# A change to a kernel

A Trainium2 kernel in raw Bass. Each change is traced through the code before it is run; then its result is given, and at the end why.

## The inputs

From the reference program:

~~~python
kernel_name = 'mk_recurrent_d4_jaxref_r8_28fdd6'
~~~

The reference program's inputs, by name, type and shape:

~~~text
L0_attn_x: float32 [4, 512, 128]
L0_attn_W_in: float32 [384, 128]
L0_attn_conv_w: float32 [192, 4]
L0_attn_conv_b: float32 [192]
L0_attn_W_gates: float32 [384, 192]
L0_attn_b_gates: float32 [384]
L0_attn_forget_base: float32 [192]
L0_attn_W_out: float32 [128, 192]
L0_ffn_weight: float32 [128, 128]
L0_ffn_disha: float32 [64, 128]
L1_attn_ln1_w: float32 [2, 128]
L1_attn_ln2_w: float32 [2, 128]
L1_attn_x_maa: float32 [2, 128]
L1_attn_w_maa: float32 [2, 128]
L1_attn_k_maa: float32 [2, 128]
L1_attn_v_maa: float32 [2, 128]
L1_attn_r_maa: float32 [2, 128]
L1_attn_g_maa: float32 [2, 128]
L1_attn_tm_w1: float32 [2, 128, 160]
L1_attn_tm_w2: float32 [2, 5, 32, 128]
L1_attn_td_w1: float32 [2, 128, 64]
L1_attn_td_w2: float32 [2, 64, 128]
L1_attn_time_decay: float32 [2, 2, 64]
L1_attn_time_first: float32 [2, 2, 64]
L1_attn_Wr: float32 [2, 128, 128]
L1_attn_Wk: float32 [2, 128, 128]
L1_attn_Wv: float32 [2, 128, 128]
L1_attn_Wo: float32 [2, 128, 128]
L1_attn_Wg: float32 [2, 128, 128]
L1_attn_gn_w: float32 [2, 128]
L1_attn_gn_b: float32 [2, 128]
L1_attn_ck_maa: float32 [2, 128]
L1_attn_cr_maa: float32 [2, 128]
L1_attn_cWk: float32 [2, 128, 384]
L1_attn_cWv: float32 [2, 384, 128]
L1_attn_cWr: float32 [2, 128, 128]
L1_attn_ln_out_w: float32 [128]
L1_ffn_Wqkv: float32 [6, 128, 3072]
L1_ffn_q_scale: float32 [6, 64]
L1_ffn_k_scale: float32 [6, 64]
L1_ffn_Wo: float32 [6, 1024, 128]
L1_ffn_ln_g: float32 [6, 128]
L1_ffn_ln_b: float32 [6, 128]
L1_ffn_W1: float32 [6, 128, 682]
L1_ffn_b1: float32 [6, 682]
L1_ffn_W2: float32 [6, 341, 128]
L1_ffn_b2: float32 [6, 128]
L2_attn_Wq: float32 [128, 128]
L2_attn_bq: float32 [128]
L2_attn_Wk: float32 [128, 128]
L2_attn_bk: float32 [128]
L2_attn_Wv: float32 [128, 128]
L2_attn_bv: float32 [128]
L2_attn_Wo: float32 [128, 128]
L2_attn_bo: float32 [128]
L2_ffn_gate_weight: float32 [16, 128]
L2_ffn_e_bias: float32 [16]
L2_ffn_gate_proj: float32 [16, 64, 128]
L2_ffn_up_proj: float32 [16, 64, 128]
L2_ffn_down_proj: float32 [16, 128, 64]
L3_attn_Wkqv: float32 [4, 128, 384]
L3_attn_Wm1: float32 [4, 128, 256]
L3_attn_bm1: float32 [4, 256]
L3_attn_Wm2: float32 [4, 128, 128]
L3_attn_bm2: float32 [4, 128]
L3_attn_gn_g: float32 [4, 128]
L3_attn_gn_b: float32 [4, 128]
L3_attn_Wf1: float32 [4, 128, 256]
L3_attn_bf1: float32 [4, 256]
L3_attn_Wf2: float32 [4, 256, 128]
L3_attn_bf2: float32 [4, 128]
L3_attn_ln_g: float32 [4, 128]
L3_attn_ln_b: float32 [4, 128]
L3_ffn_router_prob: float32 [4, 256, 4]
L3_ffn_norm_w: float32 [128]
L3_ffn_norm_b: float32 [128]
L3_ffn_q_w: float32 [128, 128]
L3_ffn_q_b: float32 [128]
L3_ffn_k_w: float32 [128, 128]
L3_ffn_k_b: float32 [128]
L3_ffn_v_w: float32 [128, 128]
L3_ffn_v_b: float32 [128]
L3_ffn_o_w: float32 [128, 128]
L3_ffn_o_b: float32 [128]
~~~

## The kernel

This version passes the check below. Parts that the changes do not touch are left out, as marked.

~~~python
from contextlib import ExitStack, contextmanager
import numpy as np
import concourse.bass as bass
from concourse import mybir
F32 = mybir.dt.float32
ALU = mybir.AluOpType
ACT = mybir.ActivationFunctionType
AX = mybir.AxisListType
P = 128
BATCH = 4
SEQ = 512
TOK = BATCH * SEQ
# ... lines 13 to 22 left out
HC = 96
# ... lines 24 to 26 left out
RAISED = 1
# ... lines 28 to 53 left out
def layer_norm(nc, m, src, dst, gamma=None, beta=None, tag="ln", mean=None, refine=True):
    ps, cen, sq, step = m.psum, m.slab(NSLAB - 1), m.slab(NSLAB - 2), m.slab(NSLAB - 3)
    mean = m.mean if mean is None else mean
    with phase(nc, f"{tag}_mean {tag}_centred {tag}_squared {tag}_var {tag}_std {tag}_own {tag}_normed") as (
# ... lines 58 to 66 left out
        def _(act):
# ... lines 68 to 70 left out
            for b in range(BATCH):
                act.wait_ge(var_ready, b + 1)
                nc.scalar.activation(sq[:, cols(b)], ps[:, 4 + b, :], ACT.Sqrt, bias=m.tiny[:, 0:1]).then_inc(std_ready, 1)
            if beta is not None:
                for b in range(BATCH):
                    act.wait_ge(normed, b + 1)
                    nc.scalar.activation(dst[:, cols(b)], cen[:, cols(b)], ACT.Identity, bias=beta)
# ... lines 78 to 114 left out
        self.slabs = ctx.enter_context(nc.sbuf_tensor("slabs", [P, NSLAB * TOK], F32))
# ... lines 116 to 126 left out
    def slab(self, i, n=1):
        return self.slabs[:, i * TOK:(i + n) * TOK]
# ... lines 129 to 135 left out
def block0(nc, m, ins, x):
# ... lines 137 to 144 left out
    ps = m.psum
# ... lines 146 to 202 left out
    with phase(nc, "gates_product gates_done rate_exp rate_ready rate_step alpha_ready alpha_sq beta_ready state_step") as (
# ... lines 204 to 215 left out
        def _(act):
# ... lines 217 to 219 left out
            for k in range(2):
                dst, bias = (forget, "b_forget") if k == 0 else (inp, "b_inp")
                for n, (c, b) in enumerate(units):
# ... lines 223 to 225 left out
                    nc.scalar.activation(dst[0:HC, c, cols(b)], ps[0:HC, n, :], ACT.Tanh, scale=0.5,
                                         bias=halved[0:HC, 2 * k + c:2 * k + c + 1]).then_inc(gates_done, 1)
            for n, (c, b) in enumerate(units):
                act.wait_ge(gates_done, n + 1)
                nc.scalar.activation(forget[0:HC, c, cols(b)], forget[0:HC, c, cols(b)], ACT.Tanh,
                                     scale=rate[0:HC, c:c + 1], bias=rate[0:HC, c:c + 1]).then_inc(alpha_ready, 1)
            for n, (c, b) in enumerate(units):
                act.wait_ge(alpha_sq, n + 1)
                nc.scalar.activation(beta[0:HC, c, cols(b)], beta[0:HC, c, cols(b)], ACT.Sqrt,
                                     bias=m.tiny[0:HC, 1:2]).then_inc(beta_ready, 1)
# ... lines 236 to 299 left out
def local_transformer(nc, m, ins, xn, g_out):
# ... lines 301 to 323 left out
    with nc.Fori(0, 6) as layer:
        with phase(nc, "layer_loaded tables_scaled") as (block, layer_loaded, tables_scaled):
# ... lines 326 to 329 left out
            def _(act):
                act.wait_ge(layer_loaded, 16)
                for k in range(4):
                    nc.scalar.activation(scaled[:, k, :], tables[:, k, :], ACT.Copy, scale=w("scales", k, 1))
# ... lines 334 to 341 left out
def local_attention(nc, m, w, tables, hA, hB):
    ps = m.psum
# ... lines 344 to 347 left out
    probs = [m.slab(16)[:, 512 * n:512 * n + 512].rearrange("p (h k) -> p h k", h=2) for n in range(2)]
# ... lines 349 to 354 left out
    scores = [m.slab(19)[:, 1024 + 320 * n:1344 + 320 * n].rearrange("p (h k) -> p h k", h=2) for n in range(2)]
# ... lines 356 to 373 left out
    with phase(nc, "ones_ready xs_ready mask_ready qk_product squared norm2_product norm_ready inv_ready rope_product "
                   "qk_ready v_product v_copied score_product masked negmax_ready exp_done "
# ... lines 376 to 378 left out
            qk_ready, v_product, v_copied, score_product, masked, negmax_ready, exp_done,
            pT_ready, pT_copied, pv_done, ctx_copied, ctxT_ready, ctxT_copied, out_product, resid_done, step, recip_step, dve_passed):
        @block.gpsimd
        def _(pool):
            def tile(b, t2, parity, g):
# ... lines 384 to 386 left out
                for side, (half, start) in enumerate(((slice(0, 64), 1), (slice(64, P), 0))):
                    nc.gpsimd.tensor_copy(xs[parity][half, :], hA[half, bass.ds(b, 1), bass.ds(t0 + start, P)]
                                          .rearrange("p o t -> p (o t)")).then_inc(xs_ready, 1)
                    pool.wait_ge(xs_ready, 2 * g + side + 1 + RAISED)
# ... lines 391 to 410 left out
        def _(pe):
            def tile(b, t2, parity, g):
# ... lines 413 to 439 left out
                def score(n):
                    pe.wait_ge(qk_ready, PAIRS * g + n + 1 + RAISED)
                    if n == 0:
                        pe.wait_ge(rope_product, 4 * g + 4 + RAISED)
                    if n == 1:
                        pe.wait_ge(norm_ready, 2 * g + 2 + RAISED)
                    if n >= 2:
                        pe.wait_ge(masked, PAIRS * g + n - 1 + RAISED)
                    for h in range(2):
                        r = slice(64 * h, 64 * h + 64)
                        q = qk[parity][r, n, 0, :]
                        nc.tensor.matmul(S(n, h)[:, 0:REACH], q, qk[1 - parity][r, n, 1, P - REACH:P], start=True, stop=True)
                        last = nc.tensor.matmul(S(n, h)[:, REACH:160], q, qk[parity][r, n, 1, :], start=True, stop=True)
                    last.then_inc(score_product, 1)
                def turn(n):
                    pe.wait_ge(exp_done, PAIRS * g + n + 1 + RAISED)
                    if n == 0:
                        pe.wait_ge(v_copied, g + 1 + RAISED)
                    if n >= 2:
                        pe.wait_ge(pT_copied, PAIRS * g + n - 1 + RAISED)
                    for h in range(2):
                        for k in range(2):
                            last = nc.tensor.transpose(PT(n)[:, h, k, :], probs[n % 2][:, h, k * P:k * P + P], m.ident)
                    last.then_inc(pT_ready, 1)
# ... lines 464 to 478 left out
                for n in range(PAIRS + 2):
                    if n < PAIRS:
                        score(n)
                    if 1 <= n <= PAIRS:
                        turn(n - 1)
# ... lines 484 to 496 left out
        def _(act):
            def tile(b, t2, parity, g):
# ... lines 499 to 506 left out
                def copy_turned(n):
                    act.wait_ge(pT_ready, PAIRS * g + n + 1 + RAISED)
                    if n >= 2:
                        act.wait_ge(pv_done, PAIRS * g + n - 1 + RAISED)
                    nc.scalar.activation(probsT[n % 2], PT(n), ACT.Copy).then_inc(pT_copied, 1)
                square(0)
                act.wait_ge(v_product, g + 1 + RAISED)
                nc.scalar.activation(v[parity][:, :, 0:64], V, ACT.Copy).then_inc(v_copied, 1)
# ... lines 515 to 517 left out
                for n in range(PAIRS + 1):
                    if n < PAIRS:
# ... lines 520 to 522 left out
                        for h in range(2):
                            last = nc.scalar.activation(probs[n % 2][:, h, 96:256], scores[n % 2][:, h, :], ACT.Exp,
                                                        scale=8.0, bias=small[n % 2][:, 2 + h:3 + h])
                        last.then_inc(exp_done, 1)
                    if n >= 1:
                        copy_turned(n - 1)
                act.wait_ge(ctxT_ready, g + 1 + RAISED)
                nc.scalar.activation(contextT, CT, ACT.Copy).then_inc(ctxT_copied, 1)
            tiles(act, tile)
        @block.vector
        def _(dve):
            def tile(b, t2, parity, g):
                t0 = t2 * 256 + parity * P
                dve.wait_ge(pv_done, PAIRS * g + RAISED)
                def rope(j):
                    dve.wait_ge(squared, 2 * g + j + 1 + RAISED)
                    dve.wait_ge(qk_ready, PAIRS * g + RAISED)
                    for k, out in ((0, qk[parity][:, 4 * j:4 * j + 4, :, :]), (1, rotated[j])):
                        for side in range(2):
                            table = tables[:, 2 * side + k:2 * side + k + 1, bass.ds(t0, P)].broadcast_to([P, 4, P])
                            last = nc.vector.tensor_tensor(out[:, :, side, :], QK[:, :, 2 * side + k, :], table, ALU.mult)
# ... lines 544 to 551 left out
                def mask(n):
                    dve.wait_ge(score_product, PAIRS * g + n + 1 + RAISED)
                    if n >= 2:
                        dve.wait_ge(exp_done, PAIRS * g + n - 1 + RAISED)
# ... lines 556 to 558 left out
                    for h in range(2):
                        last = nc.vector.tensor_tensor_reduce(scores[n % 2][:, h, :], S(n, h),
# ... lines 561 to 604 left out
def gated_feed_forward(nc, m, w, x, resid, out):
    ps = m.psum
# ... lines 607 to 609 left out
    with phase(nc, "up_product gelu_done hidden_ready down_product down_added") as (
# ... lines 611 to 633 left out
        def _(act):
            for n, (b, c) in enumerate(units):
# ... lines 636 to 639 left out
                nc.scalar.activation(gates[0:rows, n % 4, :], ps[0:rows, 2 * (n % 3) + 1, :], ACT.Gelu,
                                     bias=w("b_up", 3 + c, 1, rows)).then_inc(gelu_done, 1)
# ... lines 642 to 698 left out
def token_mix(nc, m, w, y, sx, mixes, mix_last, outs):
    ps = m.psum
# ... lines 701 to 725 left out
    with phase(nc, "shift_product scaled mixed_ready projected done low_product low_done decay_product decay_exp decay_tanh decay_step") as (
# ... lines 727 to 788 left out
        def _(act):
            for n, (f, b) in enumerate(units):
                act.wait_ge(projected, n + 1)
                func = [ACT.Tanh, ACT.Copy, ACT.Copy, ACT.Tanh, ACT.Tanh][f]
# ... lines 793 to 796 left out
            for b in range(BATCH):
                act.wait_ge(decay_product, b + 1)
                nc.scalar.activation(decay[:, cols(b)], ps[:, b, :], ACT.Exp, bias=w("time_decay")).then_inc(decay_exp, 1)
# ... lines 800 to 802 left out
def state_scan(nc, m, w, ins, decay, k, v, r, out):
    ps = m.psum
# ... lines 805 to 815 left out
    with phase(nc, "zeroed selected spread_product fed_ready state_ready read_ready gathered "
# ... lines 817 to 820 left out
        def _(act):
            with act.Fori(0, JOBS // 2) as jj:
                for p in range(2):
# ... lines 824 to 826 left out
                    nc.scalar.activation(pick[p].rearrange("p (h j) -> p h j", h=2), src, ACT.Copy).then_inc(selected, 1)
                    nc.scalar.activation(gather[p], spread[:, bass.ds(63 - j, P)], ACT.Copy).then_inc(selected, 1)
# ... lines 829 to 896 left out
    ps = m.psum
    with phase(nc, "gated wo_product") as (block, gated, wo_product):
        @block.gpsimd
        def _(pool):
            for b in range(BATCH):
                nc.gpsimd.tensor_tensor(out[:, cols(b)], out[:, cols(b)], gate[:, cols(b)], ALU.mult).then_inc(gated, 1)
        @block.tensor
        def _(pe):
            for b in range(BATCH):
                pe.wait_ge(gated, b + 1)
                nc.tensor.matmul(ps[:, b, :], w("Wo"), out[:, cols(b)], start=True, stop=True).then_inc(wo_product, 1)
        @block.vector
        def _(dve):
            for b in range(BATCH):
                dve.wait_ge(wo_product, b + 1)
                nc.vector.scalar_tensor_tensor(out=h[:, cols(b)], in0=ps[:, b, :], scalar=0.5, in1=h[:, cols(b)],
                                               op0=ALU.mult, op1=ALU.add)
def channel_mix(nc, m, w, y, sx, h):
    ps = m.psum
    kx, rx, sig = m.slab(6), m.slab(7), m.slab(8)
    hidden = [m.slab(9 + c) for c in range(3)]
    with phase(nc, "kx_ready rx_ready key_product relu_done hidden_ready receptance_product sig_ready value_product own") as (
            block, kx_ready, rx_ready, key_product, relu_done, hidden_ready, receptance_product, sig_ready, value_product, own):
        @block.vector
        def _(dve):
            for x, maa, ready in ((kx, "ck_maa", kx_ready), (rx, "cr_maa", rx_ready)):
                for b in range(BATCH):
                    nc.vector.scalar_tensor_tensor(out=x[:, cols(b)], in0=sx[:, cols(b)], scalar=w(maa),
                                                   in1=y[:, cols(b)], op0=ALU.mult, op1=ALU.add).then_inc(ready, 1)
            link = Chain(dve, own)
            for b in range(BATCH):
                dve.wait_ge(value_product, b + 1)
                dve.wait_ge(sig_ready, b + 1)
                link(nc.vector.scalar_tensor_tensor(out=sig[:, cols(b)], in0=sig[:, cols(b)], scalar=1.0, in1=ps[:, 6 + b % 2, :],
                                                    op0=ALU.add, op1=ALU.mult))
                link(nc.vector.scalar_tensor_tensor(out=h[:, cols(b)], in0=sig[:, cols(b)], scalar=0.5, in1=h[:, cols(b)],
                                                    op0=ALU.mult, op1=ALU.add))
        @block.tensor
        def _(pe):
            def value(b):
                pe.wait_ge(hidden_ready, 3 * b + 3)
                if b >= 2:
                    pe.wait_ge(own, 2 * (b - 1))
                for c in range(3):
                    last = nc.tensor.matmul(ps[:, 6 + b % 2, :], w("cWv", c * P, P), hidden[c][:, cols(b)],
                                            start=(c == 0), stop=(c == 2))
                last.then_inc(value_product, 1)
            for b in range(BATCH):
                pe.wait_ge(kx_ready, b + 1)
                for c in range(3):
                    n = 3 * b + c
                    if n >= 4:
                        pe.wait_ge(relu_done, n - 3)
                    nc.tensor.matmul(ps[:, n % 4, :], w("cWk", c * P, P), kx[:, cols(b)], start=True, stop=True).then_inc(key_product, 1)
            for b in range(BATCH):
                pe.wait_ge(rx_ready, b + 1)
                if b >= 2:
                    pe.wait_ge(sig_ready, b - 1)
                nc.tensor.matmul(ps[:, 4 + b % 2, :], w("cWr"), rx[:, cols(b)], start=True, stop=True).then_inc(receptance_product, 1)
            for b in range(BATCH):
                value(b)
        @block.scalar
        def _(act):
            for n in range(12):
                b, c = n // 3, n % 3
                act.wait_ge(key_product, n + 1)
                nc.scalar.activation(hidden[c][:, cols(b)], ps[:, n % 4, :], ACT.Relu).then_inc(relu_done, 1)
                act.wait_ge(relu_done, n + 1)
                nc.scalar.activation(hidden[c][:, cols(b)], hidden[c][:, cols(b)], ACT.Square).then_inc(hidden_ready, 1)
            for b in range(BATCH):
                act.wait_ge(receptance_product, b + 1)
                nc.scalar.activation(sig[:, cols(b)], ps[:, 4 + b % 2, :], ACT.Tanh, scale=0.5).then_inc(sig_ready, 1)
TOPK = 31
A_PARTS = [("q2", 4 * P), ("k2", 4 * P), ("v2", P), ("o2", P), ("v_row2", P), ("bq2", 4), ("bk2", 4), ("bo2", 1)]
def full_attention(nc, m, xn, out, weights, heads, scale, top, mask=None):
    ps = m.psum
    w = weights
    dh, groups = P // heads, heads // 4
    keys = m.slab(6)[:, 0:groups * SEQ].rearrange("p (g t) -> p g t", g=groups)
    v = m.slab(7)[:, 0:4 * heads * (dh + 1)].rearrange("p (t h d) -> p t h d", t=4, h=heads)
    xb = m.slab(8)[:, 0:SEQ]
    q = m.slab(8)[:, SEQ:SEQ + groups * P].rearrange("p (g t) -> p g t", g=groups)
    ctx = m.slab(8)[:, 1024:1024 + P]
# ... lines 980 to 986 stand in the diff
    kept = [m.slab(12)[:, 512 * n:512 * n + 512] for n in range(2)]
    probsT = [m.slab(13)[:, 512 * n:512 * n + 512].rearrange("p (k q) -> p k q", k=4) for n in range(2)]
    CTX = ps[:, 6, 0:heads * (dh + 1)].rearrange("p (h d) -> p h d", h=heads)
    with nc.Fori(0, BATCH) as batch:
        with phase(nc, "x_staged key_product keys_done value_product ones_set") as (
                block, x_staged, key_product, keys_done, value_product, ones_set):
            @block.vector
            def _(dve):
                nc.vector.tensor_copy(xb, xn[:, bass.ds(batch * SEQ, SEQ)]).then_inc(x_staged, 1)
                nc.vector.memset(v[:, :, :, dh:dh + 1], 1.0)
                for t in range(4):
                    dve.wait_ge(value_product, t + 1)
                    nc.vector.tensor_copy(v[:, t, :, 0:dh], ps[:, 4 + t, 0:P].rearrange("p (h d) -> p h d", h=heads))
            @block.tensor
            def _(pe):
                pe.wait_ge(x_staged, 1)
                for c in range(groups):
                    nc.tensor.matmul(ps[:, c, :], w["k"](c), xb, start=True, stop=True).then_inc(key_product, 1)
                for t in range(4):
                    nc.tensor.matmul(ps[:, 4 + t, 0:P], xb[:, t * P:t * P + P], w["v"], start=True, stop=False)
                    nc.tensor.matmul(ps[:, 4 + t, 0:P], m.ones_row, w["v_row"],
                                     start=False, stop=True).then_inc(value_product, 1)
            @block.scalar
            def _(act):
                for c in range(groups):
                    act.wait_ge(key_product, c + 1)
                    nc.scalar.activation(keys[:, c, :], ps[:, c, :], ACT.Identity, bias=w["bk"](c))
        with phase(nc, "q_product q_ready score_product scores_copied picked negmax_ready exp_done kept_ready probs_ready "
                       "pT_ready pT_copied pv_done ctx_ready ctxT_product ctxT_copied out_product out_done top_step norm_step "
                       "dve_passed pool_passed", raised=True) as (
                block, q_product, q_ready, score_product, scores_copied, picked, negmax_ready, exp_done, kept_ready, probs_ready,
                pT_ready, pT_copied, pv_done, ctx_ready, ctxT_product, ctxT_copied, out_product, out_done, top_step, norm_step,
                dve_passed, pool_passed):
            @block.tensor
            def _(pe):
                with pe.Fori(0, 4) as t:
                    u0 = t * heads
                    pe.wait_ge(out_done, t + RAISED)
                    for c in range(groups):
                        last = nc.tensor.matmul(ps[:, 7, c * P:c * P + P], w["q"](c), xn[:, bass.ds(batch * SEQ + t * P, P)],
                                                start=True, stop=True)
                    last.then_inc(q_product, 1)
                    pe.wait_ge(q_ready, groups * (t + 1) + RAISED)
                    def score(n):
                        if n < 4:
                            pe.wait_ge(scores_copied, u0 + RAISED)
                        else:
                            pe.wait_ge(scores_copied, u0 + n - 3 + RAISED)
                        rows = slice(32 * (n % 4), 32 * (n % 4) + dh)
                        nc.tensor.matmul(ps[:, n % 4, :], q[rows, n // 4, :], keys[rows, n // 4, :],
                                         start=True, stop=True).then_inc(score_product, 1)
                    def turn(n):
                        pe.wait_ge(probs_ready, u0 + n + 1 + RAISED)
                        if n >= 2:
                            pe.wait_ge(pT_copied, u0 + n - 1 + RAISED)
                        for k in range(4):
                            last = nc.tensor.transpose(ps[:, 4 + n % 2, k * P:k * P + P], probs[n % 4][:, k * P:k * P + P], m.ident)
                        last.then_inc(pT_ready, 1)
                    def weigh(n):
                        pe.wait_ge(pT_copied, u0 + n + 1 + RAISED)
                        for k in range(4):
                            last = nc.tensor.matmul(CTX[:, n, :], probsT[n % 2][:, k, :], v[:, k, n, :], start=(k == 0), stop=(k == 3))
                        last.then_inc(pv_done, 1)
# ... lines 1050 to 1059 stand in the diff
                    nc.tensor.transpose(ps[:, 7, 0:P], ctx, m.ident).then_inc(ctxT_product, 1)
                    pe.wait_ge(ctxT_copied, t + 1 + RAISED)
                    nc.tensor.matmul(ps[:, 7, 0:P], w["o"], ctxT, start=True, stop=True).then_inc(out_product, 1)
            @block.scalar
            def _(act):
                with act.Fori(0, 4) as t:
                    u0 = t * heads
                    def copy_turned(n):
                        act.wait_ge(pT_ready, u0 + n + 1 + RAISED)
                        if n >= 2:
                            act.wait_ge(pv_done, u0 + n - 1 + RAISED)
                        nc.scalar.activation(probsT[n % 2], ps[:, 4 + n % 2, :].rearrange("p (k q) -> p k q", k=4),
# ... lines 1072 to 1101 stand in the diff
            @block.vector
            def _(dve):
                with dve.Fori(0, 4) as t:
                    u0 = t * heads
                    dve.wait_ge(q_product, t + 1 + RAISED)
                    for c in range(groups):
                        nc.vector.tensor_scalar(q[:, c, :], ps[:, 7, c * P:c * P + P], w["bq"](c), None, ALU.add).then_inc(q_ready, 1)
                    steps = 7 if top else 1
                    for n in range(0, heads, 2):
# ... lines 1111 to 1120 stand in the diff
                                    hold(dve, dve_passed)
                                if k % 2 == 0:
                                    nc.vector.max(eight, wk if k else s).then_inc(top_step, 1)
                                else:
                                    nc.vector.match_replace(out=wk, in_to_replace=eight, in_values=s if k == 1 else wk,
                                                            imm_value=MASKED).then_inc(top_step, 1)
                        for side in range(2):
                            mx = tops[(n + side) % 4]
                            dve.wait_ge(top_step, (u0 + n) * steps + 2 * steps - 1 + side + RAISED)
                            nc.vector.tensor_scalar(mx[:, 32:33], mx[:, 0:1], -scale, None, ALU.mult).then_inc(negmax_ready, 1)
                    dve.wait_ge(pv_done, u0 + heads + RAISED)
                    dve.wait_ge(ctxT_product, t + RAISED)
                    link = Chain(dve, norm_step, t + RAISED)
                    link(nc.vector.reciprocal(inv, CTX[:, :, dh]))
                    nc.vector.tensor_tensor(ctx.rearrange("p (h d) -> p h d", h=heads), CTX[:, :, 0:dh],
                                            inv.rearrange("p (h o) -> p h o", o=1).broadcast_to([P, heads, dh]),
                                            ALU.mult).then_inc(ctx_ready, 1)
                    if mask is not None:
                        dve.wait_ge(ctxT_product, t + 1 + RAISED)
                        nc.vector.tensor_tensor(ctxT, ps[:, 7, 0:P], mask[:, bass.ds(t * P, P)], ALU.mult).then_inc(ctxT_copied, 1)
                    dve.wait_ge(out_product, t + 1 + RAISED)
                    o = out[:, bass.ds(batch * SEQ + t * P, P)]
                    if mask is None:
                        nc.vector.tensor_scalar(o, ps[:, 7, 0:P], w["bo"], None, ALU.add).then_inc(out_done, 1)
                    else:
                        nc.vector.scalar_tensor_tensor(out=o, in0=ps[:, 7, 0:P], scalar=w["bo"], in1=mask[:, bass.ds(t * P, P)],
                                                       op0=ALU.add, op1=ALU.mult).then_inc(out_done, 1)
            if top:
                @block.gpsimd
                def _(pool):
                    with pool.Fori(0, 4) as t:
                        u0 = t * heads
# ... lines 1153 to 1159 stand in the diff
                            nc.gpsimd.tensor_tensor(probs[n % 4], probs[n % 4], kept[n % 2], ALU.mult).then_inc(probs_ready, 1)
EXPERTS, GROUPS, PICKED_GROUPS, PICKED = 16, 4, 2, 4
M_PARTS = [("router", EXPERTS), ("gate", 8 * P), ("up", 8 * P), ("down", 8 * P), ("rows", 8 * P), ("e_bias", TOK // P * EXPERTS)]
def experts(nc, m, w, xn, g_out):
    ps = m.psum
    tiles, n = TOK // P, TOK // P * EXPERTS
    area = m.slab(6)
    sc, choice, cmp, rank, other = (area[:, 256 * i:256 * i + 256].rearrange("p (t e) -> p t e", e=EXPERTS) for i in range(5))
    pair, gsum, grank, gcmp = (area[:, 1280 + 64 * i:1344 + 64 * i].rearrange("p (t g) -> p t g", g=GROUPS) for i in range(4))
    denom = area[:, 1600:1616]
    combineT = m.slab(7)
    with phase(nc, "logits_ready sig_ready route_step turned combineT_done") as (
            block, logits_ready, sig_ready, route_step, turned, combineT_done):
        @block.tensor
        def _(pe):
            for t in range(tiles):
                last = nc.tensor.matmul(ps[:, 0, t * EXPERTS:t * EXPERTS + EXPERTS], xn[:, t * P:t * P + P], w("router"),
                                        start=True, stop=True)
            last.then_inc(logits_ready, 1)
            pe.wait_ge(turned, 1)
            for t in range(tiles):
                last = nc.tensor.transpose(ps[0:EXPERTS, 4 + t // 4, (t % 4) * P:(t % 4) * P + P], choice[:, t, :], m.ident)
            last.then_inc(turned, 1)
        @block.scalar
        def _(act):
            act.wait_ge(logits_ready, 1)
            nc.scalar.activation(sc, ps[:, 0, 0:n].rearrange("p (t e) -> p t e", e=EXPERTS), ACT.Sigmoid).then_inc(sig_ready, 1)
            act.wait_ge(turned, 2)
            for b in range(BATCH):
                nc.scalar.activation(combineT[0:EXPERTS, cols(b)], ps[0:EXPERTS, 4 + b, :], ACT.Copy)
        @block.vector
        def _(dve):
            link = Chain(dve, route_step)
            v = nc.vector
            dve.wait_ge(sig_ready, 1)
            link(v.tensor_tensor(choice, sc, w("e_bias").rearrange("p (t e) -> p t e", e=EXPERTS), ALU.add))
            c4 = choice.rearrange("p t (g k) -> p t g k", k=4)
            pairs = [(i, j) for i in range(4) for j in range(i + 1, 4)]
            for q, (i, j) in enumerate(pairs):
                dst = gsum if q == 0 else pair
                link(v.tensor_tensor(dst, c4[:, :, :, i], c4[:, :, :, j], ALU.add))
                if q:
                    link(v.tensor_tensor(gsum, gsum, pair, ALU.max))
            link(v.memset(grank, 0.0))
            rank_before(link, v, grank, gsum, gcmp, GROUPS)
            link(v.tensor_scalar(gcmp, grank, PICKED_GROUPS - 0.5, None, ALU.is_lt))
            mask = gcmp.rearrange("p t (g o) -> p t g o", o=1).broadcast_to([P, tiles, GROUPS, 4])
            link(v.tensor_tensor(other.rearrange("p t (g k) -> p t g k", k=4), c4, mask, ALU.mult))
            link(v.memset(rank, 0.0))
            rank_before(link, v, rank, other, cmp, EXPERTS)
            link(v.tensor_scalar(cmp, rank, PICKED - 0.5, None, ALU.is_lt))
            link(v.tensor_tensor(sc, sc, cmp, ALU.mult))
            link(v.reduce_sum(denom, sc, axis=AX.X))
            link(v.tensor_scalar(denom, denom, 1e-20, None, ALU.add))
            link(v.reciprocal(denom, denom))
            link(v.tensor_tensor(choice, sc, denom.rearrange("p (t o) -> p t o", o=1).broadcast_to([P, tiles, EXPERTS]), ALU.mult))
            v.memset(area[:, 1700:1701], 0.0).then_inc(turned, 1)
    acts = [m.slab(8)[:, 512 * i:512 * i + 512] for i in range(4)]
    units = [(b, c) for b in range(BATCH) for c in range(8)]
    with phase(nc, "expert_product silu_done act_step act_ready down_product down_copied") as (
            block, expert_product, silu_done, act_step, act_ready, down_product, down_copied):
        @block.tensor
        def _(pe):
            def down(n):
                b, c = units[n]
                pe.wait_ge(act_ready, n + 1)
                if b >= 2 and c == 0:
                    pe.wait_ge(down_copied, b - 1)
                last = nc.tensor.matmul(ps[:, 6 + b % 2, :], w("down", c * P, P), acts[n % 4], start=(c == 0), stop=(c == 7))
                last.then_inc(down_product, 1)
            for n, (b, c) in enumerate(units):
                if n >= 2:
                    pe.wait_ge(act_ready, n - 1)
                bank = 3 * (n % 2)
                nc.tensor.matmul(ps[:, bank, :], w("gate", c * P, P), xn[:, cols(b)], start=True, stop=True)
                nc.tensor.matmul(ps[:, bank + 1, :], w("up", c * P, P), xn[:, cols(b)], start=True, stop=True)
                nc.tensor.matmul(ps[:, bank + 2, :], w("rows", c * P, P)[0:EXPERTS, :], combineT[0:EXPERTS, cols(b)],
                                 start=True, stop=True).then_inc(expert_product, 1)
                if n >= 1:
                    down(n - 1)
# ... lines 1240 to 1315 left out
def retention(nc, m, w, falloff, h, r, batch):
    ps = m.psum
    hb, k, q = (m.slab(6)[:, 512 * i:512 * i + 512] for i in range(3))
    v = m.slab(7)[:, 0:512].rearrange("p (t d) -> p t d", t=4)
    kept = [m.slab(8)[:, 512 * n:512 * n + 512] for n in range(4)]
    keptT = [m.slab(9)[:, 512 * n:512 * n + 512].rearrange("p (k q) -> p k q", k=4) for n in range(4)]
    sums = m.slab(7)[:, 512:544]
    with phase(nc, "h_staged qk_product qk_done v_product v_done score_product decayed denom_ready divided "
# ... lines 1324 to 1327 left out
        def _(pe):
# ... lines 1329 to 1339 left out
            for t in range(4):
                pe.wait_ge(divided, t + 1)
                for c in range(t + 1):
                    last = nc.tensor.transpose(ps[:, t, c * P:c * P + P], kept[t][:, c * P:c * P + P], m.ident)
# ... lines 1344 to 1349 left out
        def copy_turned(act, t):
            act.wait_ge(turned, t + 1)
            nc.scalar.activation(keptT[t][:, 0:t + 1, :], ps[:, t, 0:(t + 1) * P].rearrange("p (k q) -> p k q", q=P),
                                 ACT.Copy).then_inc(turned_copied, 1)
        @block.scalar
        def _(act):
            nc.scalar.activation(hb, h[:, bass.ds(batch * SEQ, SEQ)], ACT.Copy).then_inc(h_staged, 1)
            for i, dst in enumerate((k, q)):
                act.wait_ge(qk_product, i + 1)
                nc.scalar.activation(dst, ps[:, i, :], ACT.Copy).then_inc(qk_done, 1)
            act.wait_ge(v_product, 1)
            nc.scalar.activation(v, ps[:, 2, :].rearrange("p (t d) -> p t d", t=4), ACT.Copy).then_inc(v_done, 1)
            for t in range(4):
                n = (t + 1) * P
                act.wait_ge(denom_ready, t + 1)
                nc.scalar.activation(kept[t][:, 0:n], kept[t][:, 0:n], ACT.Copy, scale=sums[:, 8 * t + 2:8 * t + 3]).then_inc(divided, 1)
                if t >= 1:
                    copy_turned(act, t - 1)
            copy_turned(act, 3)
        @block.vector
        def _(dve):
            link = Chain(dve, denom_step)
            for t in range(4):
# ... lines 1373 to 1375 left out
                link(nc.vector.tensor_tensor_reduce(kept[t][:, 0:n], ps[:, 4 + t, 0:n], falloff[:, t, 0:n], 1.0, 0.0,
# ... lines 1377 to 1384 left out
def retention_feed_forward(nc, m, w, r, h):
    ps = m.psum
# ... lines 1387 to 1389 left out
    with phase(nc, "m1_product silu_done a_ready m2_product m2_done sum_product centred squared square_product std_ready "
# ... lines 1391 to 1406 left out
        def _(act):
            for b in range(BATCH):
                act.wait_ge(m1_product, b + 1)
                nc.scalar.activation(a[:, cols(b)], ps[:, 2 * b + 1, :], ACT.Silu, bias=w("bm1", 1, 1)).then_inc(silu_done, 1)
            for b in range(BATCH):
                act.wait_ge(m2_product, b + 1)
                nc.scalar.activation(y[:, cols(b)], ps[:, 2 * b, :], ACT.Identity, bias=w("bm2"),
# ... lines 1414 to 1419 left out
            nc.scalar.activation(stats[:, 16:16 + BATCH], ps[:, 3, 0:BATCH], ACT.Sqrt, scale=1.0 / SEQ,
                                 bias=m.tiny[:, 0:1]).then_inc(std_ready, 1)
            for b in range(BATCH):
                act.wait_ge(scale_ready, 1)
                nc.scalar.activation(y[:, cols(b)], y[:, cols(b)], ACT.Identity, bias=w("gn_b"),
# ... lines 1425 to 1444 left out
    with phase(nc, "f1_product gelu_done f2_product") as (block, f1_product, gelu_done, f2_product):
# ... lines 1446 to 1456 left out
        def _(act):
            for n, (b, c) in enumerate(units):
                act.wait_ge(f1_product, n + 1)
                nc.scalar.activation(hidden[c][:, cols(b)], ps[:, n % 4, :], ACT.Gelu, bias=w("bf1", c, 1)).then_inc(gelu_done, 1)
# ... lines 1461 to 1553 left out
def local_layer(i, n):
    inner = HEADS1 * HD1
    turn = (np.arange(inner).reshape(HEADS1, 2, HD1 // 2)[:, ::-1]).reshape(-1)
    wq, wk, wv = (i["L1_ffn_Wqkv"][n][:, c * inner:(c + 1) * inner] for c in range(3))
    qk = np.stack([a.reshape(P, 8, P) for a in (wq, wq[:, turn], wk, wk[:, turn])], 2).reshape(P, -1)
    qs, ks, half = i["L1_ffn_q_scale"][n], i["L1_ffn_k_scale"][n], turn[:HD1]
# ... lines 1560 to 1587 left out
def spread_heads(a, heads):
    out = np.zeros((a.shape[0], heads, 32), a.dtype)
    out[:, :, :P // heads] = a.reshape(-1, heads, P // heads)
# ... lines 1591 to 1655 left out
~~~

## The check

Each version is built for the chip and then run in the instruction-level simulator with its race detector on. The run must end, and the outputs must be finite and agree with the reference within bounds. A version can fail by a data race, a semaphore race, a deadlock, NaN or inf, wrong values, a read of memory that it has not written, or a refusal by the build. The simulator fills memory that was never written with NaN and refuses most reads of bytes that still belong to an earlier tile. The race detector takes semaphore waits and drains, with what follows from them, as order. Queue order serves between TensorE's matmuls and transposes, except in the row-tile case below; on another engine it does not order a compute instruction's write after an earlier compute instruction's read, whatever the distance. It also counts as data races, when nothing orders them, two engines on one PSUM bank and 32-partition quadrant, reads included; two matmuls from different row tiles of one tiling mode into one bank and quadrant; and two Pool instructions in which different Q7 cores both read or both write the same 16 partitions, the cores being counted from each operand's start partition. A wait on an engine's compute instruction covers its earlier compute instructions. Most reads of SBUF or PSUM bytes last written under another tensor's name are refused, padding included.

## Change 1, to the kernel above

~~~diff
--- before.py
+++ after.py
@@ -980,7 +980,7 @@
     ctxT = m.slab(8)[:, 1152:1280]
     inv = m.slab(8)[:, 1280:1280 + heads]
     final = m.slab(8)[:, 1408:1408 + P]
-    scores = [m.slab(9)[:, 512 * n:512 * n + 512] for n in range(4)]
+    scores = [m.slab(9 + 5 * (n // 4))[:, 512 * (n % 4):512 * (n % 4) + 512] for n in range(8)]
     work = [m.slab(10)[:, 512 * n:512 * n + 512] for n in range(2)]
     tops = [m.slab(8)[:, 1536 + 40 * n:1576 + 40 * n] for n in range(4)]
     probs = [m.slab(11)[:, 512 * n:512 * n + 512] for n in range(4)]
@@ -1050,10 +1050,11 @@
                     for n in range(4):
                         score(n)
                     for n in range(0, heads, 2):
-                        for side in range(2):
-                            if n + 4 < heads:
-                                score(n + 4 + side)
-                            turn(n + side)
+                        turn(n)
+                        turn(n + 1)
+                        if n % 4 == 0 and n + 4 < heads:
+                            for ahead in range(4):
+                                score(n + 4 + ahead)
                         weigh(n)
                         weigh(n + 1)
                     pe.wait_ge(ctx_ready, t + 1 + RAISED)
@@ -1072,30 +1073,31 @@
                                              ACT.Copy).then_inc(pT_copied, 1)
                     def copy_scores(n):
                         act.wait_ge(score_product, u0 + n + 1 + RAISED)
-                        if n >= 4:
-                            act.wait_ge(kept_ready if top else probs_ready, u0 + n - 3 + RAISED)
+                        if n >= 8:
+                            act.wait_ge(kept_ready if top else probs_ready, u0 + n - 7 + RAISED)
                             if top:
-                                act.wait_ge(exp_done, u0 + n - 3 + RAISED)
-                        nc.scalar.activation(scores[n % 4], ps[:, n % 4, :], ACT.Copy).then_inc(scores_copied, 1)
+                                act.wait_ge(exp_done, u0 + n - 7 + RAISED)
+                        nc.scalar.activation(scores[n % 8], ps[:, n % 4, :], ACT.Copy).then_inc(scores_copied, 1)
                     def exponential(n):
                         act.wait_ge(negmax_ready, u0 + n + 1 + RAISED)
                         if n >= 4:
                             act.wait_ge(pT_ready, u0 + n - 3 + RAISED)
                         if top:
-                            nc.scalar.activation(probs[n % 4], scores[n % 4], ACT.Exp, bias=tops[n % 4][:, 32:33],
+                            nc.scalar.activation(probs[n % 4], scores[n % 8], ACT.Exp, bias=tops[n % 4][:, 32:33],
                                                  scale=scale).then_inc(exp_done, 1)
                         else:
-                            nc.scalar.activation(probs[n % 4], scores[n % 4], ACT.Exp, bias=tops[n % 4][:, 32:33],
+                            nc.scalar.activation(probs[n % 4], scores[n % 8], ACT.Exp, bias=tops[n % 4][:, 32:33],
                                                  scale=scale).then_inc(probs_ready, 1)
                     for n in range(4):
                         copy_scores(n)
                     for n in range(0, heads, 2):
                         exponential(n)
                         exponential(n + 1)
-                        for side in range(2):
-                            if n + 4 < heads:
-                                copy_scores(n + 4 + side)
-                            copy_turned(n + side)
+                        copy_turned(n)
+                        copy_turned(n + 1)
+                        if n % 4 == 0 and n + 4 < heads:
+                            for ahead in range(4):
+                                copy_scores(n + 4 + ahead)
                     act.wait_ge(ctxT_product, t + 1 + RAISED)
                     if mask is None:
                         nc.scalar.activation(ctxT, ps[:, 7, 0:P], ACT.Copy).then_inc(ctxT_copied, 1)
@@ -1111,10 +1113,12 @@
                         dve.wait_ge(scores_copied, u0 + n + 2 + RAISED)
                         if n >= 4:
                             dve.wait_ge(exp_done if top else probs_ready, u0 + n - 2 + RAISED)
+                            if top:
+                                dve.wait_ge(kept_ready, u0 + n - 2 + RAISED)
                         hold(dve, dve_passed)
                         for k in range(steps):
                             for side in range(2):
-                                mx, s, wk = tops[(n + side) % 4], scores[(n + side) % 4], work[side]
+                                mx, s, wk = tops[(n + side) % 4], scores[(n + side) % 8], work[side]
                                 eight = mx[:, 8 * (k // 2):8 * (k // 2) + 8]
                                 if k:
                                     dve.wait_ge(top_step, (u0 + n) * steps + 2 * k - 1 + side + RAISED)
@@ -1153,7 +1157,7 @@
                         for n in range(heads):
                             pool.wait_ge(negmax_ready, u0 + n + 1 + RAISED)
                             hold(pool, pool_passed)
-                            nc.gpsimd.tensor_scalar(kept[n % 2], scores[n % 4], tops[n % 4][:, TOPK - 1:TOPK], None,
+                            nc.gpsimd.tensor_scalar(kept[n % 2], scores[n % 8], tops[n % 4][:, TOPK - 1:TOPK], None,
                                                     ALU.is_ge).then_inc(kept_ready, 1)
                             pool.wait_ge(kept_ready, u0 + n + 1 + RAISED)
                             pool.wait_ge(exp_done, u0 + n + 1 + RAISED)
~~~

### Trace

1. The hunks, in order.
- Hunk 1: `scores` grows from 4 to 8 tiles. Tiles 0-3 stay in slab 9, and 4-7 go to slab 14, columns 0-2047.
- Hunk 2 (PE): `turn(n)`, `turn(n+1)`, then when `n % 4 == 0` four `score` calls (banks 0-3), then two `weigh` calls.
- Hunk 3 (ACT): the copy wait moves from n-3 to n-7 on `kept_ready`/`exp_done` or `probs_ready`. Indices become `n % 8`, and the copies are batched by four after two `copy_turned`.
- Hunk 4 (DVE): a new `kept_ready` wait at n-2 when `top`, and scores index `% 8`.
- Hunk 5 (Pool): `kept` reads `scores[n % 8]`.

2. Sizes. `9 + 5 * (n // 4)` gives 9 for n=0..3 and 14 for n=4..7. `512 * (n % 4)` tops out at 1536+512 = 2048 = TOK, so each tile stays in its slab. Slab 19 is used in `local_attention`, so slab 14 exists, inside the same tensor `slabs`. The name is unchanged and there is no new allocation.

3. Does slab 14 overlap something live? Printed neighbours are keys 6, v 7, xb/q/ctx/tops 8, work 10, probs 11, kept 12 and probsT 13. None is 14. `xn`, `out`, `mask` and the weights come from call sites that are left out. Nothing printed puts them at 14, so this stays an unseen line and is not a finding.

4. Head count. `A_PARTS` gives q2 4*P columns, so groups = 4 and heads = 16 there. Fewer heads (8 or 4) may also occur. Schedule for 16: PE does score 0-3; n=0: turn 0,1, score 4-7, weigh 0,1; n=2: turn 2,3, weigh 2,3; n=4: turn 4,5, score 8-11, weigh 4,5; n=8: turn 8,9, score 12-15. At n=12, 16 < 16 is false. Every score 0..15 is issued exactly once. For heads=8, n=0 issues 4-7 and n=4 issues none; for heads=4 only 0-3 exist.

5. ACT issues copies 0-3; n=0: exp 0,1, turned 0,1, copies 4-7; n=2: exp 2,3, turned 2,3; n=4: exp 4,5, turned 4,5, copies 8-11; n=8: copies 12-15. The order of copies matches the order of scores, so `scores_copied` counts stay index+1.

6. Can PE and ACT block each other, first trips (u0=0, RAISED left off)? Score 4-7 wait `scores_copied` 1..4, supplied by the initial copies. Copies 4-7 wait `score_product` 5..8. PE reaches those after turn 1, which waits `probs_ready` 2, from Pool with exp 1 done. ACT `copy_turned(0)`, `(1)` wait only `pT_ready` 1 and 2. PE weigh 0 then waits `pT_copied` 1, already on its way. No cycle there.

7. Group n=2: turn 2 waits `pT_copied` 1 and turn 3 waits 2, both from ACT's n=0 trip. `copy_turned(2)` waits `pv_done` 1 and `copy_turned(3)` waits 2, both from PE's n=0 weighs. These follow score 4-7, which step 6 shows reachable.

8. Group n=4: DVE waits `scores_copied` 6 (copies 4,5 at ACT n=0), `exp_done` 2 and the new `kept_ready` 2. Is the new wait a cycle? Pool's kept 1 needs `negmax_ready` 2 from DVE's n=0 trip and, through its serial order, `exp_done` 1. Neither depends on DVE n=4. Then exp 4,5, turn 4,5, and score 8-11 wait `scores_copied` 5..8, already given. Copy 8 waits `kept_ready` 1 and `exp_done` 1; copy 11 waits 4 and 4. Kept 3 needs negmax 4 and Pool's product 2, hence exp 2, which precedes on ACT. Reachable.

9. Group n=8 and last: DVE n=8 waits `scores_copied` 10, from ACT n=4. Its waits `exp_done` 6 and `kept_ready` 6 come from exp 4,5 and kept 5. Copies 12-15 wait kept 5..8, with exp 0-9 already issued. DVE n=14 waits `scores_copied` 16, given at ACT n=8, and `kept_ready` 12. All reachable.

10. Is a score tile overwritten too soon? Copy 8 writes tile 0, read by exp 0 (ACT), kept 0 (Pool), and max/match_replace 0 (DVE). `exp_done` 1 covers the first, which matters since ACT queue order does not order the write after its own earlier read. `kept_ready` 1 covers Pool's read. Kept 0 had waited `negmax_ready` 1, whose instruction waited `top_step` 13 for steps=7 side 0, the seventh step. That covers DVE. Without `top`, `probs_ready` 1 is exp 0 itself, after negmax. Copy 12 into tile 4 uses count 5, the same index shift.

11. Copies 0-7 carry no such wait. Is the next t safe? Tile 4 of t+1 was read by head 12 of t. Copy 0 waits `score_product`, after PE's `out_done` t wait. DVE gives that after `pv_done` for all heads, which follows turn 15, `probs_ready` 16, Pool's kept 15 and exp 15. So every old reader is ordered before any new copy, 4-7 included.

12. Removed cover: `scores_copied` for head n formerly implied `kept_ready` n-3 through the ACT wait. DVE rewrites `tops[(n+side) % 4]`, whose column `TOPK - 1` is read by kept n-4 and n-3. At n=4 those are heads 0 and 1, count 2; the new line waits `u0 + n - 2` = 2. At n=6 it waits 4 for heads 2 and 3. Exact. Exps reading column 32 are covered by `exp_done` at the same count. DVE's own earlier read of `mx[:, 0:1]` is covered through that same exp, which waited negmax.

13. Did other buffers lean on the tighter copies? `probs[n % 4]` is rewritten by exp n after `pT_ready` n-3, meaning turn n-4 done. `probsT[n % 2]` is guarded by `pv_done` n-1. `kept[n % 2]` at n=2 against Pool's product 0: even the old chain (negmax 3, copies 2 and 3) held no Pool dependency, so the old copy waits never supplied this order. It rests on Pool's own `pool.wait_ge(kept_ready, u0 + n + 1 + RAISED)`, which is unchanged: at head 1 it waits for kept 1, issued after product 0, and so covers product 0. `work` is rewritten only after a `top_step` wait of the new pair, which covers earlier DVE reads.

14. PSUM: score n writes bank n%4 after copy n-4 has finished, by count n-3. Row tile n%4 always goes to bank n%4, so two row tiles never share a bank. Turns use banks 4 and 5 behind `pT_copied` n-1, weighs bank 6. ACT's copy of bank k meets PE's next write to k only through those semaphores.

15. Reads: exp n reads `scores[n % 8]`, DVE and Pool the same tile, and copy n wrote it. For exp on ACT, the chain negmax n+1, DVE's `scores_copied` wait, copy n orders the read. Operands keep shapes and memory, all legal SBUF slices. `kept_ready` without `top` has no incrementer, but both new uses stand under `top` or its conditional.

16. Weighing: no cycle, missing order or wrong index appeared. The riskiest access is DVE's rewrite of `tops` while Pool may still read its threshold column, closed by `dve.wait_ge(kept_ready, u0 + n - 2 + RAISED)`. What remains is the unseen occupancy of slab 14. The forecast is a pass.

Verdict before the run: it passes the check (chance of passing: 85 in 100).

### Result

The version passed the check. It also gave the right result on a Trainium2 chip.

## Why change 1 passed

A near version failed with a data race:

~~~text
RaceCondition: Single-core race (core 0)
WRITE(slabs) without proper synchronization with prior op READ(slabs) which is Pool instruction #1823, but this WRITE is only synchronized with Pool instructions through #1822.
Prior Instruction I-6845 :  PL TensorScalarPtr out=[dt.float32@slabs_set+24576:[[40960, 128], [1, 512]]] in=[dt.float32@slabs_set+19456:[[40960, 128], [1, 512]], dt.float32@slabs_set+18030:[[40960, 128], [1, 1]]] op0=AluOpType.is_ge reverse0=False op1=AluOpType.bypass reverse1=False apply_transpose=False is_tensor_scalar_addr=False is_scalar_tensor_tensor=False is_tensor_tensor_scan=False negate_second_output=False  update:S[kept_ready]++1
[cut]
~~~

From that version to this one:

~~~diff
--- before.py
+++ after.py
@@ -1114,4 +1114,6 @@
                         if n >= 4:
                             dve.wait_ge(exp_done if top else probs_ready, u0 + n - 2 + RAISED)
+                            if top:
+                                dve.wait_ge(kept_ready, u0 + n - 2 + RAISED)
                         hold(dve, dve_passed)
                         for k in range(steps):
~~~

The place most easily broken is the reuse of `tops`. Pool's `kept` instruction reads `tops[n % 4][:, TOPK - 1:TOPK]`, and four heads later DVE's `nc.vector.max(eight, ...)` overwrites that tile. In the passing kernel before the change, DVE's `dve.wait_ge(scores_copied, u0 + n + 2 + RAISED)` covered this: copy n+1 had itself waited for `kept_ready` n-2. With eight score tiles that ACT wait moves to n-7 and no longer helps. The added `dve.wait_ge(kept_ready, u0 + n - 2 + RAISED)` restores the order directly.

The near version lacks only that line. Its message names Pool's `is_ge` with output at 24576 (`kept[0]`), data at 19456 (`scores[2]`) and threshold at 18030 = 16384 + 1536 + 80 + 30, which is column 30 of `tops[2]`. The message is cut before the write, but it is likely DVE's `max` at n=6, side 0, k=6: that one writes columns 24-31 of `tops[2]`, while the `max` at k=0 writes only columns 0-7.

At n=4 the reads of heads 0 and 1 are still covered: copies 4 and 5 follow `copy_turned(1)`, hence `probs_ready` 2. At n=6 DVE has `scores_copied` 8 and `exp_done` 4, and neither covers Pool's head 2. That fits "only synchronized with Pool instructions through #1822", against the read #1823. The rule, that a write needs a wait covering another engine's earlier read, comes from the check and the message.

The trace in hindsight. The forecast was right. Step 12 decided it: it saw that the looser ACT wait had removed the cover on `tops`, and that the new wait at n-2 (2 at n=4, 4 at n=6) restores it. Step 12 does not add that at n=4 the turn chain already covers heads 0 and 1, so the line first matters at n=6.

Step 3 rested on left-out call sites for slab 14. The pass shows that no conflict arises there in the checked run. Step 13's order on `kept[n % 2]` rests on Pool's own `kept_ready` wait, and the pass shows no race there either. Step 4's fewer head counts were a guess from unseen callers. The chip result is a separate right result and does not itself prove the ordering.

To carry over. When a buffer ring is deepened and its reuse wait loosened, list the other, shallower rings that leaned on that wait through another engine, and check that each still has a wait covering every reader.
